# A change to a kernel

A Trainium2 kernel in raw Bass. Each change is traced through the code before it is run; then its result is given, and at the end why.

## The inputs

The reference program's inputs, by name, type and shape:

~~~text
x: float32 [4, 32, 128, 128]
L0_conv_filters: float32 [24, 2, 15, 15]
L0_conv_w1: float32 [32, 768]
L0_conv_b1: float32 [32]
L1_conv_weight: float32 [32, 32, 5, 5]
L2_conv_w1: float32 [32, 128]
L2_conv_b1: float32 [128]
L2_conv_w2: float32 [128, 288]
L2_conv_b2: float32 [288]
L3_conv_weights1: float32 [32, 32, 16, 16]
~~~

## The kernel

This version passes the check below. Parts that the changes do not touch are left out, as marked.

~~~python
import math
from contextlib import ExitStack
import numpy as np
import concourse.bass as bass
from concourse import mybir
from concourse.alu_op_type import AluOpType as ALU
F32 = mybir.dt.float32
F16 = mybir.dt.float16
ACT = mybir.ActivationFunctionType
AX = mybir.AxisListType
ABSMAX = bass.bass_isa.ReduceOp.absmax
B, C, H, W = 4, 32, 128, 128
P = 128
HR, WR = H // 2, W // 2
NPIX = HR * WR
SO = 24
KF = 15
M0 = 4 * SO
TINY = 1e-30
EPS = 1e-5
PADW = WR + 8
ROW = 2 * PADW
PROWS = HR + 7
IMG_RUN = HR * ROW
PLANE = PROWS * ROW + 8
QR = 16
QRUN = QR * ROW
NQ = HR // QR
NG = B * NQ
SLOTS = 4
CQ = C // SLOTS
CHUNK = 512
NCH = NPIX // CHUNK
K1 = 9
K2 = 6
TAPS = 9
TILES = {1: [(i, 7) for i in range(0, 63, 7)] + [(63, 2)],
         2: [(i, 8) for i in range(0, 64, 8)] + [(64, 1)]}
PR1, PC1 = HR + 3, WR + 4
MODES = 16
NPAIR = C // 2
STEPS = 3 * NPAIR
BODY = 3 * SLOTS // 2
HALVES = 2
AHEAD = HALVES * BODY
FREE = 10
TT = NPIX // P
IBAS = 5
INVERSE = [(b, n) for n0, n1 in ((0, IBAS), (IBAS, NCH)) for b in range(B) for n in range(n0, n1)]
def build(nc, xt, xn, fw, w1, lw, v1, v2, w3, w3n, const, basis, ibasis, out):
    es = ExitStack()
    with es:
        def sb(name, shape, dt=F32, stack=es):
            return stack.enter_context(nc.sbuf_tensor(name, shape, dt))
        def sem(name):
            return es.enter_context(nc.semaphore(name))
        X = sb("X", [P, B * NPIX])
        cst = sb("cst", [P, CONST_COLS])
        yscale = sb("yscale", [P, 1])
        lwh = sb("lwh", [P, K1, P], F16)
        lwl = sb("lwl", [P, K1, P], F16)
        lscale = sb("lscale", [P, 1])
        bst = sb("bst", [P, B * NCH, 6])
        mv = sb("mv", [P, B, 2])
        mom = sb("mom", [P, B, 2])
        red = sb("red", [P, B, 2])
        var = sb("var", [P, B])
        std = sb("std", [P, B])
        rstd = sb("rstd", [P, B])
        shift = sb("shift", [P, B])
        fmax = sb("fmax", [P, SO])
        fall = sb("fall", [P, SO])
        frec = sb("frec", [P, SO])
        frow = sb("frow", [1, 4 * SO])
        frows = sb("frows", [1, 3, P])
        fcol = sb("fcol", [P, 3])
        wmax = sb("wmax", [P, 2])
        wall = sb("wall", [P, 2])
        wrec = sb("wrec", [P, 2])
        wload = sb("wload", [P, NPAIR * 3 * P])
        HL = sb("HL", [P, HR, 2, PADW], F16)
        mv3 = sb("mv3", [P, B, 2])
        zero16 = sb("zero16", [P, P], F16)
        zero32 = sb("zero32", [P, P])
        s0 = ExitStack()
        norm0 = sb("norm0", [P, NPIX], F32, s0)
        s0.close()
        sq = sb("sq", [P, 2, 2, CHUNK], F32, s0)
# ... lines 89 to 94 left out
        w1h = sb("w1h", [P, NPAIR, 3, P], F16, s0)
        w1l = sb("w1l", [P, NPAIR, 3, P], F16, s0)
# ... lines 97 to 101 left out
        PH = sb("PH", [P, 2, 2, PR1, PC1], F16, s1)
# ... lines 103 to 119 left out
        G = sb("G", [P, 2, B * C], F32, s3)
        XX = sb("XX", [P, 2, B, 2, C], F32, s3)
        WW = sb("WW", [P, 2, C, 2, C], F32, s3)
        R = sb("R", [P, 2, B, C], F32, s3)
        LL = sb("LL", [P, 2, 2, 4, C], F32, s3)
# ... lines 125 to 131 left out
        WL = sb("WL", [P, 2, 2, C * C], F32, s4)
# ... lines 133 to 145 left out
        pc = es.enter_context(nc.psum_tensor("pc", [P, 4, CHUNK], F32))
        py = es.enter_context(nc.psum_tensor("py", [P, 2, CHUNK], F32))
        pn = es.enter_context(nc.psum_tensor("pn", [P, CHUNK], F32))
        pw = es.enter_context(nc.psum_tensor("pw", [P, CHUNK], F32))
        py16 = py[:, :, :].bitcast(F16)
        planes = nc.dram_tensor("planes", [P, 4, PLANE], F16)
        planes_ap = planes.ap()
        def bank(i):
            return pc[:, i % 4, :] if i < 8 else py[:, i - 8, :]
        def cc(name):
            at, n = CONST_AT[name]
            return cst[:, at:at + n]
        const_in = sem("const_in")
        xt_in = [sem(f"xt_in{b}") for b in range(B)]
        fw_in = sem("fw_in")
        w1_in = sem("w1_in")
        lw_in = sem("lw_in")
        zeros_set = sem("zeros_set")
        zeros_out = sem("zeros_out")
        first_planes = [sem(f"first_planes{i}") for i in range(2)]
# ... lines 166 to 171 left out
        wmax_ready = sem("wmax_ready")
        wall_ready = sem("wall_ready")
        wrec_ready = sem("wrec_ready")
        w1_hi = sem("w1_hi")
        w1_split = sem("w1_split")
# ... lines 177 to 183 left out
        mag_done = sem("mag_done")
        maghl_done = sem("maghl_done")
        w1x_ready = sem("w1x_ready")
        w1x_free = sem("w1x_free")
        y_ready = sem("y_ready")
        group_stat = sem("group_stat")
        mag_hi = sem("mag_hi")
        filters_ready = sem("filters_ready")
        y_out = sem("y_out")
        moments = sem("moments")
        group_sums = sem("group_sums")
        var_ready = sem("var_ready")
        std_ready = sem("std_ready")
# ... lines 197 to 199 left out
        norm_ready = sem("norm_ready")
# ... lines 201 to 205 left out
        lw_scale = sem("lw_scale")
# ... lines 207 to 236 left out
        v_chain = sem("v_chain")
        p_chain = sem("p_chain")
        INJOB = 4
        LASTJOB = INJOB + 2 * B
        def job(k):
            return INJOB - 1 if k == 0 else INJOB + k
        RUNS = [(0, NG - NQ), (NG - NQ, NG - NQ + 1), (NG - NQ + 1, NG - NQ + 2), (NG - NQ + 2, NG - 1)]
        JOBS = [(1, b) for b in range(B)] + [(2, b) for b in range(B)]
        TILES_BEFORE = [sum(len(TILES[layer]) for layer, _ in JOBS[:k]) for k in range(2 * B + 1)]
        block = es.enter_context(nc.Block())
        @block.sync
        def _(sp):
            sp.dma_start(fws[:, :, :].rearrange("p g m -> p (g m)"), fw).then_inc(fw_in, 16)
            sp.dma_start(X[:, 0:NPIX], xt[:, 0:NPIX]).then_inc(xt_in[0], 16)
            sp.dma_start(cst[:, :], const).then_inc(const_in, 16)
            sp.dma_start(wload[:, :], w1).then_inc(w1_in, 16)
            for b in range(1, B):
                sp.dma_start(X[:, b * NPIX:(b + 1) * NPIX], xt[:, b * NPIX:(b + 1) * NPIX]).then_inc(xt_in[b], 16)
            sp.wait_ge(zeros_set, 2)
            for pr in range(2):
                for pcol in range(2):
                    plane = 2 * pr + pcol
                    top = (4 - pr) * ROW - pcol
                    end = top + IMG_RUN
# ... lines 261 to 268 left out
                        at = (3 + a) * ROW - (1 - e) + half * IMG_RUN // 2
                        g = 2 * a + e
                        sp.dma_start(planes_ap[0:C, plane, at:at + IMG_RUN // 2],
                                     HL[32 * g:32 * g + 32, rows, :, :].rearrange("p r h w -> p (r h w)")
                                     ).then_inc(first_planes[half], 16)
            sp.wait_ge(zeros_out, 16 * 8)
            sp.wait_ge(w1_split, 1)
            sp.dma_start(wload[:, 0:K1 * P], lw).then_inc(lw_in, 16)
            for b, q0, q1 in [(0, 0, 1), (0, 1, NQ)] + [(b, 0, NQ) for b in range(1, B)]:
                if b == 0:
                    sp.wait_ge(first_planes[q0], 64)
                else:
                    sp.wait_ge(planes_out, b * 64)
                if b == B - 1:
                    sp.dma_start(xin[0], xn[:, 0:NPIX]).then_inc(xn_in[0], 16)
                    sp.wait_ge(lw_split, 1)
                    sp.dma_start(xin[1], xn[:, NPIX:2 * NPIX]).then_inc(xn_in[1], 16)
                with sp.Fori(q0, q1) as q:
                    with sp.Fori(0, CQ) as cq:
                        for s in range(SLOTS):
                            sp.wait_ge(conv_done, q * (HALVES * STEPS) + cq * (HALVES * BODY)
                                       + (HALVES * (b * NQ * STEPS + 3 * (s // 2 - 1)) + AHEAD))
                            for plane in range(4):
                                src = bass.AP(planes, cq * (SLOTS * 4 * PLANE) + q * QRUN
                                              + ((b * C + s) * 4 * PLANE + plane * PLANE),
                                              [[ROW, 8], [1, 4], [1, QRUN]])
                                dst = patch[32 * plane:32 * plane + 32, s, :, :, :].rearrange("p r h w -> p (r h w)")
                                sp.dma_start(dst, src).then_inc(patch_in[s], 16)
            for b in range(2, B):
                sp.wait_ge(x1_done, b - 1)
                sp.dma_start(xin[b % 2], xn[:, b * NPIX:(b + 1) * NPIX]).then_inc(xn_in[b % 2], 16)
            sp.wait_ge(y_out, NG + 1)
            sp.dma_start(v1s[:, :], v1).then_inc(v_in, 16)
            sp.dma_start(v2s[:, :, :].rearrange("p t m -> p (t m)"), v2).then_inc(v_in, 16)
            sp.wait_ge(tile_out, FREE + TILES_BEFORE[2 * B])
# ... lines 304 to 325 left out
        def _(gp):
            steps = [0]
            def link(ins):
                steps[0] += 1
                ins.then_inc(p_chain, 1)
                gp.wait_ge(p_chain, steps[0])
# ... lines 332 to 334 left out
            for i in range(2):
                gp.wait_ge(wmax_ready, i + 1)
                nc.gpsimd.partition_all_reduce(wall[:, i:i + 1], wmax[:, i:i + 1], P, ABSMAX).then_inc(wall_ready, 1)
            gp.wait_ge(norm_ready, 2)
            for b in range(1, B):
                xb = X[:, b * NPIX:(b + 1) * NPIX]
# ... lines 341 to 351 left out
                for a in range(2):
                    for e in range(2):
# ... lines 354 to 356 left out
                        gp.dma_start(planes_ap[b * C:(b + 1) * C, plane, at:at + IMG_RUN],
                                     HL[32 * g:32 * g + 32, :, :, :].rearrange("p r h w -> p (r h w)")
                                     ).then_inc(planes_out, 16)
            gp.wait_ge(lw_scale, 1)
            wl = wload[:, 0:K1 * P]
            flat_h = lwh[:, :, :].rearrange("p s m -> p (s m)")
            link(nc.gpsimd.tensor_scalar(wl, wl, wrec[:, 1:2], None, ALU.mult))
            link(nc.gpsimd.tensor_copy(flat_h, wl))
            nc.gpsimd.tensor_tensor(lwl[:, :, :].rearrange("p s m -> p (s m)"), wl, flat_h,
                                    ALU.subtract).then_inc(lw_split, 1)
            gp.wait_ge(norm_ready, 3)
            for b in range(2):
                xb = X[:, b * NPIX:(b + 1) * NPIX]
# ... lines 370 to 372 left out
            def low_part(k):
                layer, b = JOBS[k]
                s = k % 2
                if k > 0:
                    gp.wait_ge(hi_done, 2 * (k + 1))
                    nc.gpsimd.tensor_tensor(PH[:, s, 1, 1:1 + HR, 1:1 + WR],
                                            t32[:, :].rearrange("p (r w) -> p r w", w=WR),
                                            PH[:, s, 0, 1:1 + HR, 1:1 + WR], ALU.subtract).then_inc(lo_done, 1)
                rows = PH[:, s, :, :, :]
                if k >= B + 2:
# ... lines 383 to 413 left out
            flat = WW[:, :, :, :, :].rearrange("p k o t i -> p (k o t i)")
            nc.gpsimd.tensor_scalar(flat, flat, w3rec[:, 0:1], 0.5, ALU.mult, ALU.mult).then_inc(ww_ready, 1)
            gp.wait_ge(ww_ready, 1)
            gp.wait_ge(XX_ready, 1)
            for b in range(B):
                nc.gpsimd.tensor_tensor(
                    prod[:, b, :, :], WW[:, 1, :, :, :].rearrange("p o t i -> p o (t i)"),
                    XX[:, 1, b, :, :].rearrange("p t i -> p (t i)").unsqueeze(1).broadcast_to([P, C, 2 * C]),
                    ALU.mult).then_inc(prod_ready, 1)
        @block.scalar
        def _(act):
            def root(j, n):
                act.wait_ge(var_ready, j + 1)
                nc.scalar.activation(std[:, 0:n], var[:, 0:n], ACT.Sqrt).then_inc(std_ready, 1)
            root(0, 1)
            act.wait_ge(norm_ready, 1)
            for half in range(2):
                rows = slice(half * HR // 2, (half + 1) * HR // 2)
                nc.scalar.activation(HL[:, rows, 0, 4:4 + WR],
                                     X[:, 0:NPIX].rearrange("p (r w) -> p r w", w=WR)[:, rows, :], ACT.Identity,
                                     bias=shift[:, 0:1], scale=rstd[:, 0:1]).then_inc(first_hi, 1)
            act.wait_ge(wrec_ready, 1)
            nc.scalar.activation(w1h[:, :, :, :].rearrange("p n t m -> p (n t m)"), wload[:, :], ACT.Identity,
                                 scale=wrec[:, 0:1]).then_inc(w1_hi, 1)
            root(1, B - 1)
            def square(t, k):
                for i in range(HALVES):
                    act.wait_ge(conv_done, t * HALVES + (i + 1 + AHEAD))
                    acc = pc[:, 2 * (k % 2) + i, :]
                    nc.scalar.activation(sq[:, k % 2, i, :], acc, ACT.Square)
                    nc.scalar.activation(acc, acc, ACT.Square).then_inc(square_done, 1)
            def root_of(t, k):
                act.wait_ge(power_done, t * HALVES + HALVES)
                nc.scalar.activation(mag[:, k % 2, :], power[:, k % 2, :], ACT.Sqrt).then_inc(mag_done, 1)
            def group_out(g):
                act.wait_ge(y_ready, g + 1)
                nc.scalar.activation(X[:, bass.ds(g * (2 * CHUNK), 2 * CHUNK)],
                                     py[:, :, :].rearrange("p h n -> p (h n)"), ACT.Identity,
                                     bias=cc("b1"), scale=yscale[:, 0:1]).then_inc(y_out, 1)
            act.wait_ge(const_in, 16)
            act.wait_ge(w1_split, 1)
            square(0, 0)
            square(1, 1)
            root_of(0, 0)
            square(2, 2)
            for run, (g0, g1) in enumerate(RUNS):
                with act.Fori(g0, g1) as g:
                    with act.Fori(0, CQ) as cq:
                        for s in range(BODY):
                            root_of(g * STEPS + cq * BODY + (s + 1), s + 1)
                            square(g * STEPS + cq * BODY + (s + 3), s + 3)
                    group_out(g)
                if run == 1:
                    root(2, B - 1)
                if run == 3:
                    root(3, 1)
            g = NG - 1
            with act.Fori(0, CQ - 1) as cq:
                for s in range(BODY):
                    root_of(cq * BODY + (g * STEPS + s + 1), s + 1)
                    square(cq * BODY + (g * STEPS + s + 3), s + 3)
# ... lines 475 to 479 left out
            def high_part(k):
                b = JOBS[k][1]
                if k:
                    root(job(k), 1)
                act.wait_ge(norm_ready, job(k) + 1)
                if k >= 2:
                    act.wait_ge(tile_done, TILES_BEFORE[k - 1])
                if k >= 1:
                    act.wait_ge(lo_done, k)
                xb = X[:, b * NPIX:(b + 1) * NPIX]
                nc.scalar.activation(PH[:, k % 2, 0, 1:1 + HR, 1:1 + WR], xb.rearrange("p (r w) -> p r w", w=WR),
                                     ACT.Identity, bias=shift[:, 0:1], scale=rstd[:, 0:1]).then_inc(hi_done, 1)
                nc.scalar.activation(t32[:, :], xb, ACT.Identity, bias=shift[:, 0:1],
                                     scale=rstd[:, 0:1]).then_inc(hi_done, 1)
            high_part(0)
            root(INJOB, 1)
            act.wait_ge(norm_ready, INJOB + 1)
            for b in range(2, B):
                xb = X[:, b * NPIX:(b + 1) * NPIX]
                nc.scalar.activation(xb, xb, ACT.Identity, bias=shift[:, b:b + 1],
                                     scale=rstd[:, b:b + 1]).then_inc(in_done, 1)
            for k in range(1, 2 * B):
                high_part(k)
            root(LASTJOB, B)
            with act.Fori(0, TT // 2) as t2:
                for s in range(2):
                    act.wait_ge(xT_done, 2 * t2 + (s + 1 + 2))
                    nc.scalar.activation(xT[:, s, :], py16[:, s, :], ACT.Identity).then_inc(xT_out, 1)
        @block.vector
        def _(ve):
            steps = [0]
            def link(ins):
                steps[0] += 1
                ins.then_inc(v_chain, 1)
                ve.wait_ge(v_chain, steps[0])
            def batch_stats(b):
                for i in range(NCH):
                    last = nc.vector.bn_stats(bst[:, i, :], X[:, b * NPIX + i * CHUNK:b * NPIX + (i + 1) * CHUNK])
                link(last)
            def aggregate(to, n):
                for i in range(n):
                    last = nc.vector.bn_aggr(to[:, i, :], bst[:, i * NCH:(i + 1) * NCH, :].rearrange("p n s -> p (n s)"))
                link(last)
            def moments_of(mv, n):
                nc.vector.tensor_copy(mom[:, 0:n, 0], mv[:, 0:n, 0])
                link(nc.vector.tensor_tensor(mom[:, 0:n, 1], mv[:, 0:n, 0], mv[:, 0:n, 0], ALU.mult))
                nc.vector.tensor_tensor(mom[:, 0:n, 1], mom[:, 0:n, 1], mv[:, 0:n, 1], ALU.add).then_inc(moments, 1)
            def finish_norm(j, n, done=None, first=0):
                r, sh = rstd[:, first:first + n], shift[:, first:first + n]
                ve.wait_ge(group_sums, j + 1)
                link(nc.vector.tensor_copy(red[:, 0:n, :].rearrange("p n s -> p (n s)"), pn[:, 0:2 * n]))
                link(nc.vector.tensor_tensor(var[:, 0:n], red[:, 0:n, 0], red[:, 0:n, 0], ALU.mult))
                link(nc.vector.tensor_tensor(var[:, 0:n], red[:, 0:n, 1], var[:, 0:n], ALU.subtract))
                nc.vector.tensor_scalar(var[:, 0:n], var[:, 0:n], 0.0, EPS, ALU.max, ALU.add).then_inc(var_ready, 1)
                ve.wait_ge(std_ready, j + 1)
                link(nc.vector.reciprocal(r, std[:, 0:n]))
                ins = nc.vector.scalar_tensor_tensor(sh, red[:, 0:n, 0], -1.0, r, ALU.mult, ALU.mult)
                if done is None:
                    link(ins)
                else:
                    ins.then_inc(done, 1)
            nc.vector.memset(zpad[:, :], 0.0).then_inc(zeros_set, 1)
            link(nc.vector.memset(HL[:, :, :, :].rearrange("p r h w -> p (r h w)").bitcast(F32), 0.0))
            ve.wait_ge(fw_in, 16)
            nc.vector.tensor_reduce(fmax[:, :], fws[:, :, :].rearrange("p g (x s) -> p s (g x)", s=SO),
                                    AX.X, ALU.max, apply_absolute_value=True).then_inc(fmax_ready, 1)
            ve.wait_ge(xt_in[0], 16)
            batch_stats(0)
            aggregate(mv, 1)
            moments_of(mv, 1)
            ve.wait_ge(fall_ready, 1)
            link(nc.vector.tensor_scalar(fall[:, :], fall[:, :], TINY, None, ALU.max))
            link(nc.vector.reciprocal(frec[:, :], fall[:, :]))
            for i in range(4):
                last = nc.vector.tensor_copy(frow[0:1, i * SO:(i + 1) * SO], fall[0:1, :])
# ... lines 555 to 578 left out
            finish_norm(0, 1, norm_ready)
            ve.wait_ge(norm_ready, 1)
            for half in range(2):
                rows = slice(half * HR // 2, (half + 1) * HR // 2)
# ... lines 583 to 586 left out
                nc.vector.tensor_tensor(HL[:, rows, 1, 4:4 + WR],
                                        norm0[:, part].rearrange("p (r w) -> p r w", w=WR),
                                        HL[:, rows, 0, 4:4 + WR], ALU.subtract).then_inc(staged, 1)
            ve.wait_ge(fcol_ready, 1)
            link(nc.vector.tensor_copy(fcol[:, :], pw[:, 0:3]))
            ve.wait_ge(w1_in, 16)
            w1s = wload[:, :].rearrange("p (n t m) -> p n t m", n=NPAIR, t=3)
            for i in range(3):
                last = nc.vector.tensor_scalar(w1s[:, :, i, :], w1s[:, :, i, :], fcol[:, i:i + 1], None, ALU.mult)
            link(last)
            nc.vector.tensor_reduce(wmax[:, 0:1], wload[:, :], AX.X, ALU.max,
                                    apply_absolute_value=True).then_inc(wmax_ready, 1)
            ve.wait_ge(wall_ready, 1)
            link(nc.vector.tensor_scalar(yscale[:, :], wall[:, 0:1], TINY, None, ALU.max))
            nc.vector.reciprocal(wrec[:, 0:1], yscale[:, :]).then_inc(wrec_ready, 1)
            for b in range(1, B):
                ve.wait_ge(xt_in[b], 16)
                for i in range(NCH):
                    last = nc.vector.bn_stats(bst[:, (b - 1) * NCH + i, :],
                                              X[:, b * NPIX + i * CHUNK:b * NPIX + (i + 1) * CHUNK])
                if b == 1:
                    ve.wait_ge(w1_hi, 1)
                    nc.vector.scalar_tensor_tensor(w1l[:, :, :, :].rearrange("p n t m -> p (n t m)"), wload[:, :],
                                                   wrec[:, 0:1], w1h[:, :, :, :].rearrange("p n t m -> p (n t m)"),
                                                   ALU.mult, ALU.subtract).then_inc(w1_split, 1)
            link(last)
            aggregate(mv, B - 1)
            moments_of(mv, B - 1)
            finish_norm(1, B - 1, norm_ready, first=1)
            ve.wait_ge(lw_in, 16)
            nc.vector.tensor_reduce(wmax[:, 1:2], wload[:, 0:K1 * P], AX.X, ALU.max,
                                    apply_absolute_value=True).then_inc(wmax_ready, 1)
            ve.wait_ge(wall_ready, 2)
            link(nc.vector.tensor_scalar(lscale[:, :], wall[:, 1:2], TINY, None, ALU.max))
            nc.vector.reciprocal(wrec[:, 1:2], lscale[:, :]).then_inc(lw_scale, 1)
            def powers(g, cq, k):
                for i in range(HALVES):
                    ve.wait_ge(square_done, g * (HALVES * STEPS) + cq * (HALVES * BODY) + (HALVES * k + i + 1))
                    acc = pc[:, 2 * (k % 2) + i, :]
                    n = 64 if k % 3 < 2 else 32
                    for j in range(64 // n):
                        last = nc.vector.tensor_tensor(
                            power[64 * i + n * j:64 * i + n * j + n, k % 2, :], acc[2 * n * j:2 * n * j + n, :],
                            sq[2 * n * j + n:2 * n * j + 2 * n, k % 2, i, :], ALU.add)
                    last.then_inc(power_done, 1)
            def split(g, cq, k):
                t = g * STEPS + cq * BODY + k
                if k % 3 == 2:
                    pair = k // 3
                    ve.wait_ge(w1x_free, g * NPAIR + cq * 2 + (pair + 1))
                    for i, wt in enumerate((w1h, w1l)):
                        nc.vector.tensor_copy(w1x[:, pair, i, :],
                                              wt[:, bass.ds(cq * 2 + pair, 1), 2, :].rearrange("p o m -> p (o m)")
                                              ).then_inc(w1x_ready, 1)
                ve.wait_ge(mag_done, t + 1)
                nc.vector.tensor_copy(mhl[:, k % BODY, 0, :], mag[:, k % 2, :]).then_inc(mag_hi, 1)
                ve.wait_ge(mag_hi, t + 1)
                nc.vector.tensor_tensor(mhl[:, k % BODY, 1, :], mag[:, k % 2, :], mhl[:, k % BODY, 0, :],
                                        ALU.subtract).then_inc(maghl_done, 1)
            def group_stats(g):
                ve.wait_ge(y_out, g + 2)
                for i in range(2):
                    nc.vector.bn_stats(bst[:, bass.ds(g * 2 + i, 1), :].rearrange("p o s -> p (o s)"),
                                       X[:, bass.ds(g * (2 * CHUNK) + i * CHUNK, CHUNK)]).then_inc(group_stat, 1)
            powers(0, 0, 0)
            powers(0, 0, 1)
            split(0, 0, 0)
            powers(0, 0, 2)
            for run, (g0, g1) in enumerate(RUNS):
                with ve.Fori(g0, g1) as g:
                    with ve.Fori(0, CQ) as cq:
                        for s in range(BODY):
                            split(g, cq, s + 1)
                            powers(g, cq, s + 3)
                    group_stats(g)
                if run == 0:
                    ve.wait_ge(group_stat, 2 * g1)
                    aggregate(mv, B - 1)
                    moments_of(mv, B - 1)
                elif run == 1:
                    finish_norm(2, B - 1, norm_ready)
                elif run == 2:
                    ve.wait_ge(x1_done, 1)
                    batch_stats(0)
                    aggregate(mv, 1)
                    moments_of(mv, 1)
                else:
                    finish_norm(job(0), 1, norm_ready)
            g = NG - 1
            with ve.Fori(0, CQ - 1) as cq:
                for s in range(BODY):
                    split(g, cq, s + 1)
                    powers(g, cq, s + 3)
# ... lines 680 to 683 left out
            group_stats(g)
            ve.wait_ge(group_stat, 2 * NG)
            link(nc.vector.bn_aggr(mv[:, 0, :], bst[:, (B - 1) * NCH:B * NCH, :].rearrange("p n s -> p (n s)")))
            moments_of(mv, 1)
            finish_norm(INJOB, 1, norm_ready, first=B - 1)
            def x1(b):
                ve.wait_ge(xn_in[b % 2], 32)
                ve.wait_ge(in_done, b - 1)
                xb = X[:, b * NPIX:(b + 1) * NPIX]
                nc.vector.tensor_tensor(xb, xb, xin[b % 2], ALU.add).then_inc(x1_done, 1)
            def prepare(k):
# ... lines 695 to 705 left out
                if layer == 2:
                    ve.wait_ge(norm_ready, job(k) + 1)
                    nc.vector.tensor_scalar(pool[:, 0:1], pn[:, 2:3], rstd[:, 0:1], shift[:, 0:1],
                                            ALU.mult, ALU.add).then_inc(pool_ready, 1)
                    filters(k)
            def filters(k):
# ... lines 712 to 714 left out
                ve.wait_ge(hid_sum, b + 1)
                nc.vector.tensor_scalar(hid[:, :], pw[:, 8:9], cc("vb1"), 0.0, ALU.add, ALU.max).then_inc(hid_ready, 1)
                ve.wait_ge(k_sum, b + 1)
                link(nc.vector.tensor_tensor(k9[:, :], pw[:, 16:16 + TAPS], cc("vb2"), ALU.add))
                nc.vector.tensor_reduce(kmax[:, :], k9[:, :], AX.X, ALU.max,
                                        apply_absolute_value=True).then_inc(kmax_ready, 1)
                ve.wait_ge(kall_ready, b + 1)
                link(nc.vector.tensor_scalar(kscale[:, b:b + 1], kall[:, :], TINY, None, ALU.max))
# ... lines 723 to 735 left out
                nc.vector.tensor_tensor(W2l[:, b % 2, :, :].rearrange("p s m -> p (s m)"), flat, fh,
                                        ALU.subtract).then_inc(filters_ready, 1)
            def evict(k):
                layer, b = JOBS[k]
# ... lines 740 to 757 left out
            nc.vector.tensor_tensor(PH[:, 0, 1, 1:1 + HR, 1:1 + WR], t32[:, :].rearrange("p (r w) -> p r w", w=WR),
                                    PH[:, 0, 0, 1:1 + HR, 1:1 + WR], ALU.subtract).then_inc(lo_done, 1)
            prepare(1)
            x1(2)
# ... lines 762 to 775 left out
            for part, (t0, t1) in enumerate([(0, 4), (4, 8), (8, TT // 2)]):
                with ve.Fori(t0, t1) as t2:
                    for s in range(2):
# ... lines 779 to 788 left out
                        nc.vector.tensor_tensor(xhl[:, s, 1, :], tile, xhl[:, s, 0, :],
                                                ALU.subtract).then_inc(xg_ready, 1)
                if part == 0:
                    ve.wait_ge(w3_in, 64)
                    nc.vector.tensor_reduce(w3max[:, :], WL[:, :, :, :].rearrange("p k t n -> p (k t n)"), AX.X,
                                            ALU.max, apply_absolute_value=True).then_inc(w3max_ready, 1)
                elif part == 1:
                    ve.wait_ge(w3all_ready, 1)
                    link(nc.vector.tensor_scalar(w3all[:, :], w3all[:, :], TINY, None, ALU.max))
                    nc.vector.tensor_scalar(oscale[:, :], w3all[:, :], 1.0 / H, None, ALU.mult)
                    nc.vector.reciprocal(w3rec[:, :], w3all[:, :]).then_inc(w3rec_ready, 1)
            ve.wait_ge(spec_done, 1)
            cosw = cc("cosw").rearrange("p (k g) -> p k g", k=2)
# ... lines 802 to 847 left out
            def add(i):
                b, n = INVERSE[i]
                ve.wait_ge(inv_done, i + 1)
                xc = X[:, b * NPIX + n * CHUNK:b * NPIX + (n + 1) * CHUNK]
                nc.vector.scalar_tensor_tensor(xc, pc[:, i % 4, :], oscale[:, 0:1], xc,
                                               ALU.mult, ALU.add).then_inc(inv_out, 1)
            mixed(0)
            for b in range(1, B):
# ... lines 856 to 861 left out
        def _(pe):
# ... lines 863 to 866 left out
            nc.tensor.sem_inc(xT_done, 2)
            def stats(j, n, pooled=False):
                pe.wait_ge(moments, j + 1)
                ins = nc.tensor.matmul(pn[:, 0:2 * n], cc("channel" if j in (2, INJOB) else "group"),
                                       mom[:, 0:n, :].rearrange("p n s -> p (n s)"), start=True, stop=True)
                if pooled:
                    ins = nc.tensor.matmul(pn[:, 2:4], cc("channel"), mom[:, 0:1, :].rearrange("p n s -> p (n s)"),
                                           start=True, stop=True)
                ins.then_inc(group_sums, 1)
# ... lines 876 to 882 left out
            pe.wait_ge(zeros_set, 2)
            def conv(k, quad, freed=None):
                pair, kind = k // 3, k % 3
                slot = [(2 * pair + j) % SLOTS for j in range(2)]
                if kind == 0:
                    for j in range(2):
                        pe.wait_ge(patch_in[slot[j]], quad * 64 + 64)
                for i in range(HALVES):
                    if freed is not None:
                        pe.wait_ge(power_done, freed + (i + 1))
                    if kind < 2:
                        tiles = [(0, P, slot[i], kind, 128 * kind)]
                    else:
                        tiles = [(64 * j, 64, slot[j], i, 256 + 64 * i) for j in range(2)]
                    mm = 0
                    for kt in range(2):
                        for wt, h in ((0, 0), (0, 1), (1, 0)):
                            for at, n, sl, half, w in tiles:
                                last = nc.tensor.matmul(
                                    pc[at:at + n, 2 * (k % 2) + i, :], fwx[:, wt, kt, w:w + n],
                                    patch[:, sl, 8 * half:8 * half + 8, h, 4 * kt:4 * kt + WR],
                                    start=(mm == 0), stop=(mm == 5))
                            mm += 1
                    last.then_inc(conv_done, 1)
            def mix(g, cq, k, first=False):
                pe.wait_ge(maghl_done, g * STEPS + cq * BODY + (k + 1))
                pair, kind = k // 3, k % 3
# ... lines 910 to 916 left out
                else:
                    pe.wait_ge(w1x_ready, g * (2 * NPAIR) + cq * 4 + (2 * pair + 2))
                    for i, h in ((0, 0), (0, 1), (1, 0)):
                        for half, to in ((0, slice(64, 128)), (1, slice(0, 64))):
                            last = nc.tensor.matmul(py[to, half, :], w1x[:, pair, i, to], mhl[:, k % BODY, h, :],
                                                    start=False, stop=False)
                    last.then_inc(w1x_free, 1)
            def zeros(to, start, stop):
                return nc.tensor.matmul(to, zero16[:, :], zero16[:, :].unsqueeze(1).broadcast_to([P, 4, P]),
                                        start=start, stop=stop)
            def step(g, cq, s, ahead=True, first=False):
                if ahead:
                    conv(s + 3, g * CQ + cq + (s + 3) // BODY,
                         g * (HALVES * STEPS) + cq * (HALVES * BODY) + HALVES * (s + 1))
                mix(g, cq, s, first)
            def close_sum():
                for h in range(2):
                    last = zeros(py[:, h, :], False, True)
                last.then_inc(y_ready, 1)
            conv(0, 0)
            conv(1, 0)
            pe.wait_ge(w1_split, 1)
            stats(1, B - 1)
            conv(2, 0, 0)
            for run, (g0, g1) in enumerate(RUNS):
                with pe.Fori(g0, g1) as g:
                    for s in range(BODY):
                        step(g, 0, s, first=True)
                    with pe.Fori(1, CQ) as cq:
                        for s in range(BODY):
                            step(g, cq, s)
                    close_sum()
                if run == 1:
                    stats(2, B - 1)
                elif run == 3:
                    stats(job(0), 1)
            g = NG - 1
            for s in range(BODY):
                step(g, 0, s, first=True)
            with pe.Fori(1, CQ - 1) as cq:
                for s in range(BODY):
# ... lines 958 to 962 left out
            pe.wait_ge(lw_split, 1)
            def window_sum(k, to, row, rows, done=True):
                layer, b = JOBS[k]
                nx, cols = (3, WR + 1) if layer == 1 else (3, WR)
# ... lines 967 to 998 left out
            def filter_net(k):
                b = JOBS[k][1]
                if b == 0:
                    pe.wait_ge(v_in, 32)
                pe.wait_ge(pool_ready, b + 1)
                nc.tensor.matmul(pw[:, 8:9], v1s[:, :], pool[0:C, 0:1], start=True, stop=True).then_inc(hid_sum, 1)
                pe.wait_ge(hid_ready, b + 1)
                for t in range(TAPS):
                    last = nc.tensor.matmul(pw[:, 16 + t:17 + t], v2s[:, t, :], hid[:, :], start=True, stop=True)
                last.then_inc(k_sum, 1)
# ... lines 1009 to 1019 left out
            def transposes(t, s):
                pe.wait_ge(xg_ready, t + 1)
                for i in range(2 * B):
                    last = nc.tensor.transpose(py16[:, s % 2, i * P:(i + 1) * P],
                                               xhl[:, s % 2, i // B, i % B * P:(i % B + 1) * P], ident16[:, :])
                last.then_inc(xT_done, 1)
            def spectrum(t, s, t4):
                pe.wait_ge(xT_out, t + 1)
                pe.wait_ge(bas_in[s], t4 * 16 + 16)
                for m in range(4):
                    for wt, h in ((0, 0), (0, 1), (1, 0)):
                        last = nc.tensor.matmul(pc[:, m, :], bas[:, s, wt, m * P:(m + 1) * P],
                                                xT[:, s % 2, h * B * P:(h + 1) * B * P], start=False, stop=False)
                last.then_inc(spec_tile, 1)
# ... lines 1034 to 1066 left out
def _const_columns():
    widths = [("group", P), ("channel", P), ("ident", P), ("mirror", 4 * P), ("taps", TAPS * 4 * K2), ("chan", C),
              ("cosw", 8), ("sinw", 8), ("cos", 8), ("sin", 8), ("one", 1), ("b1", 1), ("vb1", 1), ("vb2", TAPS)]
    at, where = 0, {}
    for name, n in widths:
        where[name] = (at, n)
        at += n
    return where, at
CONST_AT, CONST_COLS = _const_columns()
# ... lines 1076 to 1105 left out
def _bases():
    m = np.arange(MODES * MODES)
    pos = np.arange(NPIX)
    turns = (m[:, None] // MODES * (pos[None, :] // WR) + m[:, None] % MODES * (pos[None, :] % WR)) % HR
    angle = 2 * math.pi * turns / HR
    cas = np.stack([np.cos(angle) + np.sin(angle), np.cos(angle) - np.sin(angle)]).reshape(4, P, NPIX)
    high = cas.astype(np.float16)
    parts = np.stack([high, (cas - high).astype(np.float16)])
    basis = parts.reshape(2, 4 * P, TT, P).transpose(2, 3, 0, 1).reshape(TT, P, 2 * 4 * P)
    ibasis = parts.reshape(2, 4, P, NCH, CHUNK).transpose(3, 2, 0, 1, 4).reshape(NCH, P, 2 * 4 * CHUNK)
    return np.ascontiguousarray(basis), np.ascontiguousarray(ibasis)
def _phases(v):
    v = v.reshape(B, C, HR, 2, WR, 2).transpose(3, 5, 1, 0, 2, 4)
    return np.ascontiguousarray(v).reshape(P, B * NPIX)
def _filters(f):
    out = np.zeros((P, 2, 2, 2, 2, SO), f.dtype)
    for p in range(P):
        i2, plane, j2 = p // 4 % 8, p // 32, p % 4
        i, j = 2 * i2 + plane // 2, 2 * j2 + plane % 2
        for kt in range(2):
            for a in range(2):
                for e in range(2):
                    dx, dy = i - a, 8 * kt + j - e
                    if 0 <= dx < KF and 0 <= dy < KF:
                        out[p, kt, :, a, e, :] = f[:, :, dy, dx].T
    return out.reshape(P, 4 * M0)
def _mix(w):
    one = np.zeros((C, 4, SO, 4, C), w.dtype)
    for g in range(4):
        one[:, g, :, g, :] = w.reshape(C, C, SO).transpose(1, 2, 0)
    rows = one.reshape(NPAIR, 2, M0, P).transpose(1, 2, 0, 3)
    out = np.empty((P, NPAIR, 3, P), w.dtype)
    out[:, :, 0] = rows[:, :64].reshape(P, NPAIR, P)
    out[:, :, 1] = rows[:, 32:].reshape(P, NPAIR, P)
    out[:64, :, 2] = rows[:, 64:].reshape(64, NPAIR, P)
    out[64:, :, 2] = rows[:, :32].reshape(64, NPAIR, P)
    return out.reshape(P, NPAIR * 3 * P)
# ... lines 1143 to 1155 left out
def _modes(w):
    n = np.roll(np.flip(w, (-2, -1)), (1, 1), (-2, -1))
    return [np.ascontiguousarray(v.transpose(2, 3, 1, 0)).reshape(2, P, C * C) for v in (w, n)]
def kernel(x, L0_conv_filters, L0_conv_w1, L0_conv_b1, L1_conv_weight, L2_conv_w1, L2_conv_b1, L2_conv_w2,
# ... lines 1160 to 1164 left out
    parts["b1"] = np.tile(np.asarray(L0_conv_b1), 4)[:, None]
    parts["vb1"] = np.asarray(L2_conv_b1)[:, None]
    parts["vb2"] = np.tile(np.asarray(L2_conv_b2).reshape(C, TAPS), (4, 1))
# ... lines 1168 to 1172 left out
    arrays = {
# ... lines 1174 to 1179 left out
        "v2": np.ascontiguousarray(np.tile(np.asarray(L2_conv_w2).reshape(P, C, TAPS).transpose(0, 2, 1),
# ... lines 1181 to 1188 left out
    t = {n: nc.dram_tensor(n, a.shape, F16 if a.dtype == np.float16 else F32, kind="ExternalInput").ap() for n, a in arrays.items()}
    out = nc.dram_tensor("out", (P, B * NPIX), F32, kind="ExternalOutput").ap()
# ... lines 1191 to 1196 left out
~~~

## The check

Each version is built for the chip and then run in the instruction-level simulator with its race detector on. The run must end, and the outputs must be finite and agree with the reference within bounds. A version can fail by a data race, a semaphore race, a deadlock, NaN or inf, wrong values, a read of memory that it has not written, or a refusal by the build. The simulator fills memory that was never written with NaN and refuses most reads of bytes that still belong to an earlier tile.

## Change 1, to the kernel above

~~~diff
--- before.py
+++ after.py
@@ -61,6 +61,7 @@
         lwl = sb("lwl", [P, K1, P], F16)
         lscale = sb("lscale", [P, 1])
         bst = sb("bst", [P, B * NCH, 6])
+        bstx = sb("bstx", [P, (B - 1) * NCH, 6])
         mv = sb("mv", [P, B, 2])
         mom = sb("mom", [P, B, 2])
         red = sb("red", [P, B, 2])
@@ -75,6 +76,8 @@
         frows = sb("frows", [1, 3, P])
         fcol = sb("fcol", [P, 3])
         wmax = sb("wmax", [P, 2])
+        w1max = sb("w1max", [P, 3 * NPAIR])
+        w1col = sb("w1col", [P, 3])
         wall = sb("wall", [P, 2])
         wrec = sb("wrec", [P, 2])
         wload = sb("wload", [P, NPAIR * 3 * P])
@@ -156,7 +159,8 @@
             at, n = CONST_AT[name]
             return cst[:, at:at + n]
         const_in = sem("const_in")
-        xt_in = [sem(f"xt_in{b}") for b in range(B)]
+        xt0_in = sem("xt0_in")
+        xt_in = sem("xt_in")
         fw_in = sem("fw_in")
         w1_in = sem("w1_in")
         lw_in = sem("lw_in")
@@ -187,6 +191,7 @@
         w1x_free = sem("w1x_free")
         y_ready = sem("y_ready")
         group_stat = sem("group_stat")
+        x_stat = sem("x_stat")
         mag_hi = sem("mag_hi")
         filters_ready = sem("filters_ready")
         y_out = sem("y_out")
@@ -240,18 +245,20 @@
         LASTJOB = INJOB + 2 * B
         def job(k):
             return INJOB - 1 if k == 0 else INJOB + k
-        RUNS = [(0, NG - NQ), (NG - NQ, NG - NQ + 1), (NG - NQ + 1, NG - NQ + 2), (NG - NQ + 2, NG - 1)]
+        RUNS = [(0, 1), (1, 2), (2, 3), (3, NG - NQ), (NG - NQ, NG - NQ + 1), (NG - NQ + 1, NG - NQ + 2),
+                (NG - NQ + 2, NG - 1)]
+        XSUM = 3
         JOBS = [(1, b) for b in range(B)] + [(2, b) for b in range(B)]
         TILES_BEFORE = [sum(len(TILES[layer]) for layer, _ in JOBS[:k]) for k in range(2 * B + 1)]
         block = es.enter_context(nc.Block())
         @block.sync
         def _(sp):
             sp.dma_start(fws[:, :, :].rearrange("p g m -> p (g m)"), fw).then_inc(fw_in, 16)
-            sp.dma_start(X[:, 0:NPIX], xt[:, 0:NPIX]).then_inc(xt_in[0], 16)
+            for h in range(2):
+                part = slice(h * NPIX // 2, (h + 1) * NPIX // 2)
+                sp.dma_start(X[:, part], xt[:, part]).then_inc(xt0_in, 16)
             sp.dma_start(cst[:, :], const).then_inc(const_in, 16)
             sp.dma_start(wload[:, :], w1).then_inc(w1_in, 16)
-            for b in range(1, B):
-                sp.dma_start(X[:, b * NPIX:(b + 1) * NPIX], xt[:, b * NPIX:(b + 1) * NPIX]).then_inc(xt_in[b], 16)
             sp.wait_ge(zeros_set, 2)
             for pr in range(2):
                 for pcol in range(2):
@@ -272,8 +279,6 @@
                                      HL[32 * g:32 * g + 32, rows, :, :].rearrange("p r h w -> p (r h w)")
                                      ).then_inc(first_planes[half], 16)
             sp.wait_ge(zeros_out, 16 * 8)
-            sp.wait_ge(w1_split, 1)
-            sp.dma_start(wload[:, 0:K1 * P], lw).then_inc(lw_in, 16)
             for b, q0, q1 in [(0, 0, 1), (0, 1, NQ)] + [(b, 0, NQ) for b in range(1, B)]:
                 if b == 0:
                     sp.wait_ge(first_planes[q0], 64)
@@ -294,6 +299,13 @@
                                               [[ROW, 8], [1, 4], [1, QRUN]])
                                 dst = patch[32 * plane:32 * plane + 32, s, :, :, :].rearrange("p r h w -> p (r h w)")
                                 sp.dma_start(dst, src).then_inc(patch_in[s], 16)
+                        if (b, q0) == (0, 0):
+                            for later in range(1, B):
+                                sp.dma_start(X[:, bass.ds(cq * CHUNK + later * NPIX, CHUNK)],
+                                             xt[:, bass.ds(cq * CHUNK + later * NPIX, CHUNK)]).then_inc(xt_in, 16)
+                if (b, q0) == (0, 0):
+                    sp.wait_ge(w1_split, 1)
+                    sp.dma_start(wload[:, 0:K1 * P], lw).then_inc(lw_in, 16)
             for b in range(2, B):
                 sp.wait_ge(x1_done, b - 1)
                 sp.dma_start(xin[b % 2], xn[:, b * NPIX:(b + 1) * NPIX]).then_inc(xn_in[b % 2], 16)
@@ -433,9 +445,10 @@
                                      X[:, 0:NPIX].rearrange("p (r w) -> p r w", w=WR)[:, rows, :], ACT.Identity,
                                      bias=shift[:, 0:1], scale=rstd[:, 0:1]).then_inc(first_hi, 1)
             act.wait_ge(wrec_ready, 1)
-            nc.scalar.activation(w1h[:, :, :, :].rearrange("p n t m -> p (n t m)"), wload[:, :], ACT.Identity,
-                                 scale=wrec[:, 0:1]).then_inc(w1_hi, 1)
-            root(1, B - 1)
+            w1s = wload[:, :].rearrange("p (n t m) -> p n t m", n=NPAIR, t=3)
+            for i in range(3):
+                nc.scalar.activation(w1h[:, :, i, :], w1s[:, :, i, :], ACT.Identity,
+                                     scale=w1col[:, i:i + 1]).then_inc(w1_hi, 1)
             def square(t, k):
                 for i in range(HALVES):
                     act.wait_ge(conv_done, t * HALVES + (i + 1 + AHEAD))
@@ -451,7 +464,6 @@
                                      py[:, :, :].rearrange("p h n -> p (h n)"), ACT.Identity,
                                      bias=cc("b1"), scale=yscale[:, 0:1]).then_inc(y_out, 1)
             act.wait_ge(const_in, 16)
-            act.wait_ge(w1_split, 1)
             square(0, 0)
             square(1, 1)
             root_of(0, 0)
@@ -463,9 +475,11 @@
                             root_of(g * STEPS + cq * BODY + (s + 1), s + 1)
                             square(g * STEPS + cq * BODY + (s + 3), s + 3)
                     group_out(g)
-                if run == 1:
+                if run == 2:
+                    root(1, B - 1)
+                elif run == XSUM + 1:
                     root(2, B - 1)
-                if run == 3:
+                elif run == XSUM + 3:
                     root(3, 1)
             g = NG - 1
             with act.Fori(0, CQ - 1) as cq:
@@ -512,11 +526,13 @@
                 steps[0] += 1
                 ins.then_inc(v_chain, 1)
                 ve.wait_ge(v_chain, steps[0])
-            def batch_stats(b):
+            def batch_stats(b, loaded=None):
                 for i in range(NCH):
+                    if loaded is not None and i % (NCH // 2) == 0:
+                        ve.wait_ge(loaded, 16 * (i // (NCH // 2) + 1))
                     last = nc.vector.bn_stats(bst[:, i, :], X[:, b * NPIX + i * CHUNK:b * NPIX + (i + 1) * CHUNK])
                 link(last)
-            def aggregate(to, n):
+            def aggregate(to, n, bst=bst):
                 for i in range(n):
                     last = nc.vector.bn_aggr(to[:, i, :], bst[:, i * NCH:(i + 1) * NCH, :].rearrange("p n s -> p (n s)"))
                 link(last)
@@ -543,8 +559,7 @@
             ve.wait_ge(fw_in, 16)
             nc.vector.tensor_reduce(fmax[:, :], fws[:, :, :].rearrange("p g (x s) -> p s (g x)", s=SO),
                                     AX.X, ALU.max, apply_absolute_value=True).then_inc(fmax_ready, 1)
-            ve.wait_ge(xt_in[0], 16)
-            batch_stats(0)
+            batch_stats(0, xt0_in)
             aggregate(mv, 1)
             moments_of(mv, 1)
             ve.wait_ge(fall_ready, 1)
@@ -591,34 +606,16 @@
             link(nc.vector.tensor_copy(fcol[:, :], pw[:, 0:3]))
             ve.wait_ge(w1_in, 16)
             w1s = wload[:, :].rearrange("p (n t m) -> p n t m", n=NPAIR, t=3)
-            for i in range(3):
-                last = nc.vector.tensor_scalar(w1s[:, :, i, :], w1s[:, :, i, :], fcol[:, i:i + 1], None, ALU.mult)
-            link(last)
-            nc.vector.tensor_reduce(wmax[:, 0:1], wload[:, :], AX.X, ALU.max,
-                                    apply_absolute_value=True).then_inc(wmax_ready, 1)
+            link(nc.vector.tensor_reduce(w1max[:, :], wload[:, :].rearrange("p (n m) -> p n m", m=P), AX.X, ALU.max,
+                                         apply_absolute_value=True))
+            by_kind = w1max[:, :].rearrange("p (n t) -> p n t", t=3)
+            link(nc.vector.tensor_tensor(by_kind, by_kind, fcol[:, :].unsqueeze(1).broadcast_to([P, NPAIR, 3]),
+                                         ALU.mult))
+            nc.vector.tensor_reduce(wmax[:, 0:1], w1max[:, :], AX.X, ALU.max).then_inc(wmax_ready, 1)
             ve.wait_ge(wall_ready, 1)
             link(nc.vector.tensor_scalar(yscale[:, :], wall[:, 0:1], TINY, None, ALU.max))
-            nc.vector.reciprocal(wrec[:, 0:1], yscale[:, :]).then_inc(wrec_ready, 1)
-            for b in range(1, B):
-                ve.wait_ge(xt_in[b], 16)
-                for i in range(NCH):
-                    last = nc.vector.bn_stats(bst[:, (b - 1) * NCH + i, :],
-                                              X[:, b * NPIX + i * CHUNK:b * NPIX + (i + 1) * CHUNK])
-                if b == 1:
-                    ve.wait_ge(w1_hi, 1)
-                    nc.vector.scalar_tensor_tensor(w1l[:, :, :, :].rearrange("p n t m -> p (n t m)"), wload[:, :],
-                                                   wrec[:, 0:1], w1h[:, :, :, :].rearrange("p n t m -> p (n t m)"),
-                                                   ALU.mult, ALU.subtract).then_inc(w1_split, 1)
-            link(last)
-            aggregate(mv, B - 1)
-            moments_of(mv, B - 1)
-            finish_norm(1, B - 1, norm_ready, first=1)
-            ve.wait_ge(lw_in, 16)
-            nc.vector.tensor_reduce(wmax[:, 1:2], wload[:, 0:K1 * P], AX.X, ALU.max,
-                                    apply_absolute_value=True).then_inc(wmax_ready, 1)
-            ve.wait_ge(wall_ready, 2)
-            link(nc.vector.tensor_scalar(lscale[:, :], wall[:, 1:2], TINY, None, ALU.max))
-            nc.vector.reciprocal(wrec[:, 1:2], lscale[:, :]).then_inc(lw_scale, 1)
+            link(nc.vector.reciprocal(wrec[:, 0:1], yscale[:, :]))
+            nc.vector.tensor_scalar(w1col[:, :], fcol[:, :], wrec[:, 0:1], None, ALU.mult).then_inc(wrec_ready, 1)
             def powers(g, cq, k):
                 for i in range(HALVES):
                     ve.wait_ge(square_done, g * (HALVES * STEPS) + cq * (HALVES * BODY) + (HALVES * k + i + 1))
@@ -650,6 +647,12 @@
                                        X[:, bass.ds(g * (2 * CHUNK) + i * CHUNK, CHUNK)]).then_inc(group_stat, 1)
             powers(0, 0, 0)
             powers(0, 0, 1)
+            ve.wait_ge(wrec_ready, 1)
+            for i in range(3):
+                ve.wait_ge(w1_hi, i + 1)
+                last = nc.vector.scalar_tensor_tensor(w1l[:, :, i, :], w1s[:, :, i, :], w1col[:, i:i + 1],
+                                                      w1h[:, :, i, :], ALU.mult, ALU.subtract)
+            last.then_inc(w1_split, 1)
             split(0, 0, 0)
             powers(0, 0, 2)
             for run, (g0, g1) in enumerate(RUNS):
@@ -658,19 +661,38 @@
                         for s in range(BODY):
                             split(g, cq, s + 1)
                             powers(g, cq, s + 3)
+                        if run == 1:
+                            for b in range(1, B):
+                                nc.vector.bn_stats(
+                                    bstx[:, bass.ds(cq + (b - 1) * NCH, 1), :].rearrange("p o s -> p (o s)"),
+                                    X[:, bass.ds(cq * CHUNK + b * NPIX, CHUNK)]).then_inc(x_stat, 1)
                     group_stats(g)
                 if run == 0:
+                    ve.wait_ge(xt_in, 16 * (B - 1) * NCH)
+                elif run == 1:
+                    ve.wait_ge(x_stat, (B - 1) * NCH)
+                    aggregate(mv, B - 1, bstx)
+                    moments_of(mv, B - 1)
+                    ve.wait_ge(lw_in, 16)
+                    nc.vector.tensor_reduce(wmax[:, 1:2], wload[:, 0:K1 * P], AX.X, ALU.max,
+                                            apply_absolute_value=True).then_inc(wmax_ready, 1)
+                elif run == 2:
+                    finish_norm(1, B - 1, norm_ready, first=1)
+                    ve.wait_ge(wall_ready, 2)
+                    link(nc.vector.tensor_scalar(lscale[:, :], wall[:, 1:2], TINY, None, ALU.max))
+                    nc.vector.reciprocal(wrec[:, 1:2], lscale[:, :]).then_inc(lw_scale, 1)
+                elif run == XSUM:
                     ve.wait_ge(group_stat, 2 * g1)
                     aggregate(mv, B - 1)
                     moments_of(mv, B - 1)
-                elif run == 1:
+                elif run == XSUM + 1:
                     finish_norm(2, B - 1, norm_ready)
-                elif run == 2:
+                elif run == XSUM + 2:
                     ve.wait_ge(x1_done, 1)
                     batch_stats(0)
                     aggregate(mv, 1)
                     moments_of(mv, 1)
-                else:
+                elif run == XSUM + 3:
                     finish_norm(job(0), 1, norm_ready)
             g = NG - 1
             with ve.Fori(0, CQ - 1) as cq:
@@ -935,9 +957,8 @@
                 last.then_inc(y_ready, 1)
             conv(0, 0)
             conv(1, 0)
+            conv(2, 0, 0)
             pe.wait_ge(w1_split, 1)
-            stats(1, B - 1)
-            conv(2, 0, 0)
             for run, (g0, g1) in enumerate(RUNS):
                 with pe.Fori(g0, g1) as g:
                     for s in range(BODY):
@@ -946,9 +967,11 @@
                         for s in range(BODY):
                             step(g, cq, s)
                     close_sum()
-                if run == 1:
+                if run == 2:
+                    stats(1, B - 1)
+                elif run == XSUM + 1:
                     stats(2, B - 1)
-                elif run == 3:
+                elif run == XSUM + 3:
                     stats(job(0), 1)
             g = NG - 1
             for s in range(BODY):
~~~

### Trace

1. Hunks in order.
- `bstx` [P, 24, 6], `w1max` [P, 48] and `w1col` [P, 3] are new, about 0.8 KiB per partition.
- The list `xt_in[b]` becomes `xt0_in` plus one `xt_in`; `x_stat` is new.
- RUNS has seven entries and XSUM = 3.
- SP loads image 0 in two DMAs. Images 1 to 3 load inside the first quad's `cq` loop, and `lw` loads after that quad.
- ACT makes `w1h` in three parts with `w1col`. `root(1, B - 1)` moves to run 2, and one `w1_split` wait goes.
- VectorE: `batch_stats` takes `loaded`, w1 is no longer scaled in place, the `w1l` split moves, and the image statistics and lw maxima move into runs 0 to 2.
- PE: `conv(2, 0, 0)` goes ahead of the `w1_split` wait, and `stats(1)` moves to run 2.

2. Geometry. NPIX = 64·64 = 4096, NCH = 8, CQ = 8, NQ = 4, NG = 16. RUNS is (0,1), (1,2), (2,3), (3,12), (12,13), (13,14), (14,15), contiguous over groups 0 to 14. The old cuts at 12, 13 and 14 are now the ends of runs 3, 4 and 5, and XSUM + 1 to XSUM + 3 match the jobs of old runs 1 to 3.

3. Image 0 load. SP issues, with no wait between, for h = 0 and 1: `sp.dma_start(X[:, part], xt[:, part]).then_inc(xt0_in, 16)`. The parts are columns 0:2048 and 2048:4096. VectorE does `ve.wait_ge(loaded, 16 * (i // (NCH // 2) + 1))`: 16 at i = 0 and 32 at i = 4.
Does 16 mean that the first half has landed? Each DMA gives its 16 as separate engine completions. The Trainium skill's DMA page says that completion is not FIFO per issuing engine, and that with two DMAs in flight on one semaphore a wait for the first multiple of 16 can be met by the later one's early completions. For instance, 15 engines finish the first DMA and one engine finishes both: the count is 16 while one engine's partitions are still unwritten. Then `bn_stats(bst[:, 0, :], X[:, 0:512])` reads bytes in flight.
No other wait stands between: `fw_in` precedes it and concerns another DMA. The wait at 32 is the full total and is sound. So the wait for 16 can be met by different increments.

4. Does the unchanged code wait for a partial count of concurrent DMAs in this way? `patch_in` is waited at 64 per four DMAs per slot, with reissue behind `conv_done`; `v_in` is waited at 32 of 32; `first_planes` has one semaphore per half. The removed `xt_in` list had one semaphore per load. The visible pattern gives no support to an ordered pair.

5. The other shared load, `xt_in`: 8 trips of `cq` times 3 images is 24 DMAs. VectorE waits `16 * (B - 1) * NCH` = 384, the full total. Trip 0 writes X columns 4096:4608, 8192:8704 and 12288:12800; trip 7 ends at 16384. The later reads `X[:, bass.ds(cq * CHUNK + b * NPIX, CHUNK)]` are in run 1, after that wait. Sound.

6. Could the run 0 wait hang? SP issues the 24 DMAs in quad 0's loop, then waits `w1_split` before the `lw` load. `w1_split` needs `powers(0, 0, 1)` and the three `w1_hi`, which come before any dependence on later patches. PE's `conv(2, 0, 0)` needs only `power_done` 1 and 2, from `powers(0, 0, 0)`. ACT produces `w1_hi` before `square(0, 0)`. No cycle here.

7. w1 data. `w1max` is reduced from 48 groups of 128, linked, multiplied by `fcol`, linked, then reduced. The last reduce has no absolute value; the entries are magnitudes times column scales. The lines that form `fcol` are left out, so their sign is not shown, though it is built from `fall`, an absolute maximum clamped at TINY. `w1col` follows a linked `wrec`, and ACT reads it after `wrec_ready`. VectorE waits `wrec_ready` and `w1_hi` 1, 2, 3 before each `w1l` part, and `last.then_inc(w1_split, 1)` follows the third. The `lw` load overwrites `wload` only after that.

8. ACT's removed wait. `sq` is placed where `norm0` was. Can `square` overwrite unread `norm0`? ACT passes `wrec_ready` first. VectorE increments that after the `staged` subtracts in program order and through linked steps, so the last reader has finished. Closed.

9. Statistics order. Run 1 fills `bstx`, index 0+0 up to 7+16 = 23. `x_stat` is waited at 24, then `aggregate(mv, B - 1, bstx)` and `moments` = 2. PE's `stats(1)` after run 2 waits 2, VectorE's `finish_norm(1, ...)` waits `group_sums` 2, and ACT's `root(1, B - 1)` waits `var_ready` 2. `group_stats` writes `bst` rows 2g, separate from `bstx`. GpSimd waits `norm_ready` 2, then fills the planes that SP needs for image 1, first needed by convs ahead in group 3. No cycle. `wmax_ready` 2 comes after run 1 and `wall_ready` 2 is waited after run 2.

10. Weighing. Steps 5 to 9 close. Step 3 does not: the 16-count wait on `xt0_in` has two unordered DMAs behind it. It is met at the very start, and its nature is a semaphore that different increments can satisfy; the data race on X is its consequence. The doubt is whether the detector treats two DMAs of one queue as ordered. The forecast is a semaphore race at `ve.wait_ge(loaded, 16 * ...)`.

Verdict before the run: it fails with a semaphore race (chance of passing: 14 in 100).

### Result

The version failed with a semaphore race.

~~~text
SemaphoreRace: DVE (I-2222) waits for semaphore $101 xt0_in >= 16, which can be met by SP (I-53) (incremented it to 16) and also by SP (I-54) (incremented it to 32): on hardware the wait may pass after either.
~~~

## Trying a fix

Step 3 found this fault. The message's xt0_in >= 16 is VectorE's wait at i = 0; I-53 and I-54 are SP's two unordered half loads, shown bringing the count to 16 and 32. Each half needs a semaphore of its own, as the removed list had one per load.

~~~diff
--- before.py
+++ after.py
@@ -160,5 +160,5 @@
             return cst[:, at:at + n]
         const_in = sem("const_in")
-        xt0_in = sem("xt0_in")
+        xt0_in = [sem(f"xt0_in{h}") for h in range(2)]
         xt_in = sem("xt_in")
         fw_in = sem("fw_in")
@@ -257,5 +257,5 @@
             for h in range(2):
                 part = slice(h * NPIX // 2, (h + 1) * NPIX // 2)
-                sp.dma_start(X[:, part], xt[:, part]).then_inc(xt0_in, 16)
+                sp.dma_start(X[:, part], xt[:, part]).then_inc(xt0_in[h], 16)
             sp.dma_start(cst[:, :], const).then_inc(const_in, 16)
             sp.dma_start(wload[:, :], w1).then_inc(w1_in, 16)
@@ -530,5 +530,5 @@
                 for i in range(NCH):
                     if loaded is not None and i % (NCH // 2) == 0:
-                        ve.wait_ge(loaded, 16 * (i // (NCH // 2) + 1))
+                        ve.wait_ge(loaded[i // (NCH // 2)], 16)
                     last = nc.vector.bn_stats(bst[:, i, :], X[:, b * NPIX + i * CHUNK:b * NPIX + (i + 1) * CHUNK])
                 link(last)
~~~

The two waits take xt0_in[0] at i = 0 and xt0_in[1] at i = 4. Each reaches 16 only through its own half's DMA, so every bn_stats reads landed columns, and the early start on the first half stays. One semaphore is added, giving four with xt_in and x_stat, as many as the old list held. The waits on xt_in (384) and x_stat (24) are full totals. What remains is a fault hidden behind this early stop, in the moved statistics or left-out lines. Chance of passing: 82 in 100.

The patched version passed the check.

The run confirms that the `xt0_in` race is gone and that no second fault hid behind it in this check; the patched version was not run on a chip. The patch cures the fault: `xt0_in[0]` and `xt0_in[1]` each count one DMA. It gives up nothing of the change, since the two loads still go out with no wait between them, and adds no order beyond what the reads need. No other printed place needs mending.

## Why change 1 failed

The deciding rule is on the Trainium skill's DMA page: one semaphore per in-flight slot, because a wait for a partial total over two DMAs in flight can pass early. The parent kernel had one image 0 load, with its own `xt_in[0]`.

A run on a chip could go wrong: `bn_stats` could read part of X before it lands. The skill page reports stale partitions on trn2 from this pattern; this kernel was not run there.

The trace in hindsight. The forecast was right, and step 3 decided it. Step 4's list leaves out `planes_out`, waited at `b * 64`, whose producer loop is partly unprinted; the verdict does not rest on it. Step 7 rests on unprinted lines for the sign of `fcol`. The result settles step 10's doubt: two DMAs of SP were not taken as ordered. The `xt_in` load of step 5, 24 DMAs against a wait of 384, stands unchanged in the patched version, which passed.

To carry over. When one load is split into several DMAs that share a semaphore and are issued with no wait between them, check whether any wait is for less than the total of those in flight; such a wait names no particular DMA, even when one queue issued them all.
